# A change to a kernel

A Trainium2 kernel in raw Bass. Each change is traced through the code before it is run; then its result is given, and at the end why.

## The inputs

The reference program's inputs, by name, type and shape:

~~~text
x: float32 [8, 256, 256]
ctx_1024: float32 [8, 120, 256]
L0_xattn_Wq: float32 [256, 512]
L0_xattn_Wkv: float32 [256, 1024]
L0_xattn_null_kv: float32 [2, 64]
L0_xattn_ln_q_g: float32 [512]
L0_xattn_ln_q_b: float32 [512]
L0_xattn_ln_out_g: float32 [512]
L0_xattn_ln_out_b: float32 [512]
L0_xattn_Wout: float32 [512, 256]
L0_ffn_norm_weight: float32 [256]
L0_ffn_router_w: float32 [8, 256]
L0_ffn_router_b: float32 [8]
L0_ffn_fc1_w: float32 [8, 1024, 256]
L0_ffn_fc1_b: float32 [8, 1024]
L0_ffn_fc2_w: float32 [8, 256, 1024]
L0_ffn_fc2_b: float32 [8, 256]
~~~

## The kernel

This version passes the check below. Parts that the changes do not touch are left out, as marked.

~~~python
from contextlib import ExitStack
import concourse.bass as bass
from concourse import mybir
ALU = mybir.AluOpType
ACT = mybir.ActivationFunctionType
AX = mybir.AxisListType
F32 = mybir.dt.float32
F32R = mybir.dt.float32r
BF16 = mybir.dt.bfloat16
I32 = mybir.dt.int32
U32 = mybir.dt.uint32
P = 128
EPS = 1e-5
TOP_BIT = 30
FAR = 999.0
def steps(eng, n, stages, between=None):
    lag = max(l for l, _ in stages)
    head = lag + 2
    pairs = (n - max(0, *(-l for l, _ in stages)) - head) // 2
    def step(i):
        for l, stage in stages:
            if 0 <= i - l < n:
                stage(i - l, (i - l) % 2, (i - l) // 2)
    for i in range(head):
        step(i)
    if between:
        between()
    if pairs > 1:
        with eng.Fori(0, pairs) as j:
            for h in range(2):
                for l, stage in stages:
                    first = head + h - l
                    stage(2 * j + first, first % 2, j + first // 2)
    else:
        pairs = 0
    for i in range(head + 2 * pairs, n + lag):
        step(i)
def at_least(eng, sem, value):
    if isinstance(value, int) and value <= 0:
        return
    eng.wait_ge(sem, value)
def wait_apart(eng, sem, value, passes):
    at_least(eng, sem, value)
    if not isinstance(value, int):
        eng.sem_inc(passes)
def xattn_experts(nc, a, out, xn_dram):
    NB, NX, H = 8, 256, 256
    M = a["ctxT"].shape[-1]
    M1 = M + 1
    INNER = a["wq"].shape[-1]
    HEADS, HD = 8, INNER // 8
    C = INNER // P
    KH = H // P
    T = NB * NX
    NT = T // P
    E = a["w1T"].shape[0]
    FF = a["w1T"].shape[-1]
    FC = FF // P
    CAP = T // E
    CS = CAP // P
    ET = E * NT
    assert ET == P and CS == 2
    ctx = ExitStack()
    with ctx:
        def sb(name, shape, dt=F32):
            return ctx.enter_context(nc.sbuf_tensor(name, shape, dt))
        attention = ExitStack()
        def sba(name, shape, dt=F32):
            return attention.enter_context(nc.sbuf_tensor(name, shape, dt))
        def pb(name):
            return ctx.enter_context(nc.psum_tensor(name, [P, 512], F32))
        def sem(name):
            return ctx.enter_context(nc.semaphore(name))
        def sem2(name):
            return [sem(name + "_even"), sem(name + "_odd")]
        const = sb("const", [P, 5, P])
        ident, upper, group, before, ones = (const[:, i, :] for i in range(5))
        constb = sb("constb", [P, 4, P], BF16)
        identb, upperb, groupb, beforeb = (constb[:, i, :] for i in range(4))
        slots = sb("slots", [P, CAP])
        slotsb = sb("slotsb", [P, CAP], BF16)
        tokid = sb("tokid", [P, ET, 2])
        go = sb("go", [P, C])
        bo = sb("bo", [P, C])
        bout = sb("bout", [P, H])
        nw = sb("nw", [P, KH])
        rw = sb("rw", [P, KH, E])
        rb = sb("rb", [P, E])
        b1 = sb("b1", [P, E, FC])
        b2 = sb("b2", [P, E, H])
        nullk = sb("nullk", [P, C])
        nnullk = sb("nnullk", [P, C])
        mhalf = sb("mhalf", [P, 2])
        stat1 = sb("stat1", [P, 2, 6])
        mv1 = sb("mv1", [P, 2, 2])
        var1 = sb("var1", [P, 2, 1])
        r1 = sb("r1", [P, 2, 1])
        nm1 = sb("nm1", [P, 2, 1])
        x1 = sb("x1", [P, 2, H])
        xn = sb("xn", [P, 2, H])
# ... lines 101 to 135 left out
        wk = sba("wk", [P, KH, INNER])
        wv = sba("wv", [P, KH, INNER])
        wq = sba("wq", [P, KH, INNER])
        wo = sba("wo", [P, C, H])
        bow = sba("bow", [P, C, P])
        gq = sba("gq", [P, INNER])
        bq = sba("bq", [P, INNER])
        wqsum = sba("wqsum", [P, KH])
        wqmean = sba("wqmean", [P, KH])
        cT = sba("cT", [P, 2, KH, M])
        nkmax0 = sba("nkmax0", [P, 2, C])
        nkmax = sba("nkmax", [P, 2, C])
        nulld = sba("nulld", [P, 2, C])
        kexp = sba("kexp", [P, 2, C, M1])
        ksum = sba("ksum", [P, 2, C])
        krec = sba("krec", [P, 2, C])
        keT = sba("keT", [M1, INNER])
        vs = sba("vs", [M1, 2, INNER])
# ... lines 154 to 158 left out
        squares = sba("squares", [P, 2, INNER], BF16)
# ... lines 160 to 181 left out
        hm = sb("hm", [P, FC, CAP])
        hm_hi = sb("hm_hi", [P, FC, CAP], F32R)
        hm_lo = sb("hm_lo", [P, FC, CAP], F32R)
        yb = sb("yb", [P, 2, CS, H])
        ys = sb("ys", [P, 2, CS, H])
        bank = [pb(f"bank{i}") for i in range(8)]
        s_in = sem("s_in")
        s_mid = sem("s_mid")
        s_late = sem("s_late")
        s_prep = sem("s_prep")
        s_mean = sem("s_mean")
        s_null = sem("s_null")
        s_const = sem("s_const")
        s_ctx = sem2("s_ctx")
        s_k = sem("s_k")
        s_v = sem("s_v")
        s_kneg = sem("s_kneg")
        s_kexp = sem("s_kexp")
        s_vs = sem("s_vs")
        s_keT = sem("s_keT")
        s_keTs = sem("s_keTs")
# ... lines 203 to 260 left out
        s_hml = sem("s_hml")
        s_y = sem("s_y")
        s_yb = sem("s_yb")
        s_ys = sem("s_ys")
        s_sc = sem2("s_sc")
        s_pass_dve, s_pass_pool, s_pass_sp = sem("s_pass_dve"), sem("s_pass_pool"), sem("s_pass_sp")
        G = FC // 2
        def quarter(w, p, j):
            w = w[:] if p is None else w[:, p]
            rows, cols = w.shape[1], w.shape[2]
            if rows == KH:
                return w[:, j // 2, (j % 2) * (cols // 2):(j % 2 + 1) * (cols // 2)]
            return w[:, 2 * j:2 * j + 2, :]
        def bcast(ap, n):
            return ap.rearrange("(a n) -> a n", a=1).to_broadcast([P, n])
        PREP_BIAS = 1 + C
        PREP_GAIN = PREP_BIAS + 3 * KH + 1 + C
        PREP_DONE = PREP_GAIN + 1 + C + KH
        CONSTS = 9
        SM_PROB = 5
        ROUNDS = TOP_BIT // 2
        masks = bank[4][:, :].bitcast(BF16)
        SEL_RANKS, SEL_DONE = 2, 14
        def bit_counted(k):
            return 2 + 6 * k + 3
        BIT_MASKS = bit_counted(ROUNDS - 1) + 5
        early = ((wk[:], a["wk"]), (nullk[:], a["nullk"]), (wv[:], a["wv"]), (const[:], a["const"]))
        middle = ((wq[:], a["wq"]), (wo[:], a["wo"]), (go[:], a["go"]), (bo[:], a["bo"]), (nw[:], a["nw"]),
                  (rw[:], a["rw"]), (slots[:], bcast(a["slots"], CAP)), (tokid[:], a["tokid"]))
        late = ((gq[:], bcast(a["gq"], INNER)), (bq[:], bcast(a["bq"], INNER)), (rb[:], bcast(a["rb"], E)), (b1[:], a["b1"]),
                (b2[:].rearrange("p e h -> p (e h)"), bcast(a["b2"], E * H)),
                (more[:].rearrange("p k j -> p (k j)"), bcast(a["more"], 2 * TOP_BIT)))
        block = ctx.enter_context(nc.Block())
        @block.sync
        def _(sp):
            def ctx_load(b, p, r):
                wait_apart(sp, s_v, b - 1, s_pass_sp)
                sp.dma_start(cT[:, p], a["ctxT"][b]).then_inc(s_ctx[p], 16)
            def w_load(e, p, r):
                wait_apart(sp, s_w1l, 4 * e, s_pass_sp)
                sp.dma_start(w1[:], a["w1T"][e]).then_inc(s_w1, 16)
                wait_apart(sp, s_w2l, 4 * e, s_pass_sp)
                sp.dma_start(w2[:], a["w2T"][e]).then_inc(s_w2, 16)
            def x_load(t, p, r):
                wait_apart(sp, s_eps, 3 * (t - 1), s_pass_sp)
                wait_apart(sp, s_q, t - 1, s_pass_sp)
                sp.dma_start(xT[:, p], a["xT"][r][:, :, p * P:(p + 1) * P]).then_inc(s_x[p], 16)
                sp.dma_start(xs[:, p], a["x"][r][p * P:(p + 1) * P, :]).then_inc(s_x[p], 16)
            ctx_load(0, 0, 0)
            for dst, src in early:
                sp.dma_start(dst, src).then_inc(s_in, 16)
            for p in range(2):
                sp.dma_start(vs[M:M1, p, :], a["nullv"]).then_inc(s_null, 16)
            ctx_load(1, 1, 0)
            for dst, src in middle:
                sp.dma_start(dst, src).then_inc(s_mid, 16)
            for t in range(2):
                x_load(t, t, 0)
            for dst, src in late:
                sp.dma_start(dst, src).then_inc(s_late, 16)
            w_load(0, 0, 0)
            steps(sp, NB - 2, [(0, lambda b, p, r: ctx_load(b + 2, p, r + 1))])
            def xr_load(t, p, r):
                wait_apart(sp, s_x1, t - 1, s_pass_sp)
                sp.dma_start(xr[:, p], a["x"][r][p * P:(p + 1) * P, :]).then_inc(s_xr[p], 16)
            def x1_store(t, p, r):
                wait_apart(sp, s_x1, t + 1, s_pass_sp)
                sp.dma_start(out[r][p * P:(p + 1) * P, :], x1[:, p]).then_inc(s_x1st[p], 16)
            def xn_store(t, p, r):
                wait_apart(sp, s_xn, t + 1, s_pass_sp)
                sp.dma_start(xn_dram[r][p * P:(p + 1) * P, :], xn[:, p]).then_inc(s_xnst[p], 16)
            steps(sp, NT, [(0, lambda t, p, r: None if isinstance(t, int) and t < 2 else x_load(t, p, r)),
                           (5, xr_load), (7, x1_store), (8, xn_store)])
            steps(sp, E - 1, [(0, lambda e, p, r: w_load(e + 1, 1 - p, r + p))])
        @block.tensor
        def _(pe):
            K, V, TK, CKV = bank[0], bank[1], bank[2], bank[3]
            mean_q, mean_o, bias_o = bank[4], bank[5], bank[6]
            def k_and_v(b, p, r):
                pe.wait_ge(s_ctx[p], 16 * (r + 1))
                at_least(pe, s_kexp, b)
                for c in range(C):
                    for k in range(KH):
                        mm = pe.matmul(K[:, c * M:(c + 1) * M], wk[:, k, c * P:(c + 1) * P], cT[:, p, k, :],
                                       start=(k == 0), stop=(k == KH - 1))
                mm.then_inc(s_k, 1)
                at_least(pe, s_vs, b)
                for k in range(KH):
                    mm = pe.matmul(V[0:M, :], cT[:, p, k, :], wv[:, k, :], start=(k == 0), stop=(k == KH - 1))
                mm.then_inc(s_v, 1)
            def k_turn(b, p, r):
                pe.wait_ge(s_kexp, b + 1)
                at_least(pe, s_keTs, b)
                for c in range(C):
                    mm = pe.transpose(TK[0:M1, c * P:(c + 1) * P], kexp[:, p, c, :], ident)
                mm.then_inc(s_keT, 1)
            def k_times_v(b, p, r):
                pe.wait_ge(s_keTs, b + 1)
                pe.wait_ge(s_vs, b + 1)
                at_least(pe, s_kv, b)
                for c in range(C):
                    mm = pe.matmul(CKV[:, c * P:(c + 1) * P], keT[:, c * P:(c + 1) * P],
                                   vs[:, p, c * P:(c + 1) * P], start=True, stop=True)
                mm.then_inc(s_ctxkv, 1)
            def weight_means():
                pe.wait_ge(s_mid, 16 * len(middle))
                for k in range(KH):
                    mm = pe.matmul(mean_q[:, 0:INNER], ones, wq[:, k, :], start=(k == 0), stop=(k == KH - 1))
                mm.then_inc(s_mean, 1)
                pe.wait_ge(s_prep, PREP_BIAS)
                for c in range(C):
                    mm = pe.matmul(bias_o[:, 0:H], bow[:, c, :], wo[:, c, :], start=(c == 0), stop=(c == C - 1))
                mm.then_inc(s_mean, 1)
                pe.wait_ge(s_prep, PREP_GAIN)
                for c in range(C):
                    mm = pe.matmul(mean_o[:, 0:H], ones, wo[:, c, :], start=(c == 0), stop=(c == C - 1))
                mm.then_inc(s_mean, 1)
            pe.wait_ge(s_in, 16 * len(early))
            pe.wait_ge(s_null, 32)
            steps(pe, NB, [(1, k_turn), (0, k_and_v), (1, k_times_v)], weight_means)
            Q, O = bank[0:2], bank[2:4]
            TQ, TO, W, X = bank[4:8]
            def queries(t, p, r):
                pe.wait_ge(s_x[p], 32 * (r + 1))
                at_least(pe, s_u, t - 1)
                for k in range(KH):
                    mm = pe.matmul(Q[p][:, :], xT[:, p, k, :], wq[:, k, :], start=(k == 0), stop=(k == KH - 1))
                mm.then_inc(s_q, 1)
            def q_turn(t, p, r):
                pe.wait_ge(s_qe, t + 1)
                at_least(pe, s_qTs, t)
                for c in range(C):
                    mm = pe.transpose(TQ[:, c * P:(c + 1) * P], zq[:, p, c * P:(c + 1) * P], ident)
                mm.then_inc(s_qT, 1)
            def attend(t, p, r):
                pe.wait_ge(s_qTs, t + 1)
                if isinstance(t, int) and t < 2:
                    pe.wait_ge(s_kv, NB)
                at_least(pe, s_os, t - 1)
                for c in range(C):
                    mm = pe.matmul(O[p][:, c * P:(c + 1) * P], qT[:, c * P:(c + 1) * P], kv[:, r, c, :],
                                   start=True, stop=True)
                mm.then_inc(s_o, 1)
            def o_turn(t, p, r):
                pe.wait_ge(s_os, t + 1)
                at_least(pe, s_oTs, t)
                for c in range(C):
                    mm = pe.transpose(TO[:, c * P:(c + 1) * P], os_[:, p, c * P:(c + 1) * P], ident)
                mm.then_inc(s_oT, 1)
            def project(t, p, r):
                pe.wait_ge(s_oTs, t + 1)
                at_least(pe, s_x1, t)
                for c in range(C):
                    mm = pe.matmul(W[:, 0:H], oT[:, c * P:(c + 1) * P], wo[:, c, :],
                                   start=(c == 0), stop=(c == C - 1))
                mm.then_inc(s_w, 1)
            def xn_turn(t, p, r):
                pe.wait_ge(s_xn, t + 1)
                at_least(pe, s_logit, t)
                for k in range(KH):
                    mm = pe.transpose(X[:, k * P:(k + 1) * P], xn[:, p, k * P:(k + 1) * P], ident)
                mm.then_inc(s_xnT, 1)
            def route(t, p, r):
                pe.wait_ge(s_xnTs, t + 1)
                for k in range(KH):
                    mm = pe.matmul(X[:, H:H + E], xnT[:, k * P:(k + 1) * P], rw[:, k, :],
                                   start=(k == 0), stop=(k == KH - 1))
                mm.then_inc(s_lg, 1)
            pe.wait_ge(s_kexp, NB)
            pe.wait_ge(s_vs, NB)
            pe.wait_ge(s_prep, PREP_DONE)
            steps(pe, NT, [(4, o_turn), (0, queries), (7, xn_turn), (3, attend), (2, q_turn), (7, route),
                           (4, project)])
            SEL = bank[0]
            pe.wait_ge(s_sm, SM_PROB)
            pe.transpose(SEL[:, 0:P], prob[:].rearrange("p e t -> p (e t)"), ident).then_inc(s_pT, 1)
            for k in range(ROUNDS):
                pe.wait_ge(s_bit, bit_counted(k))
# ... lines 439 to 449 left out
            LIST, XE = bank[0], bank[1]
            HB, Y = bank[2:6], bank[6:8]
# ... lines 452 to 460 left out
            def xe_turn(e, p, r):
                pe.wait_ge(s_xe[p], 32 * (r + 1))
                at_least(pe, s_xes, 2 * KH * e)
                for s in range(CS):
                    for k in range(KH):
                        mm = pe.transpose(XE[:, k * CAP + s * P:k * CAP + (s + 1) * P],
                                          xe[:, p, s, k * P:(k + 1) * P], ident)
                mm.then_inc(s_xeT, 1)
# ... lines 469 to 496 left out
            steps(pe, E, [(0, lists), (1, first), (1, lambda e, p, r: second(0, e, p)), (0, xe_turn),
                          (1, lambda e, p, r: second(1, e, p))])
        @block.vector
        def _(dve):
            K, CKV = bank[0], bank[3]
            mean_q, mean_o, bias_o = bank[4], bank[5], bank[6]
            dve.wait_ge(s_in, 16 * len(early))
            dve.tensor_scalar(nnullk[:], nullk[:], -1.0, None, ALU.mult).then_inc(s_prep, 1)
            dve.wait_ge(s_prep, 1)
            def weights():
                dve.wait_ge(s_mid, 16 * len(middle))
                for c in range(C):
                    dve.tensor_scalar(bow[:, c, :], ones, bo[:, c:c + 1], float(H), ALU.mult, ALU.mult)\
                       .then_inc(s_prep, 1)
                for k in range(KH):
                    if k == 0:
                        dve.wait_ge(s_mean, 1)
                    dve.tensor_tensor(wq[:, k, :], wq[:, k, :], mean_q[:, 0:INNER], ALU.subtract)\
                       .then_inc(s_prep, 1)
                dve.wait_ge(s_prep, PREP_BIAS + KH)
                for k in range(KH):
                    dve.tensor_reduce(wqsum[:, k:k + 1], wq[:, k, :], AX.X, ALU.add).then_inc(s_prep, 1)
                dve.wait_ge(s_prep, PREP_BIAS + 2 * KH)
                dve.tensor_scalar(wqmean[:], wqsum[:], 1.0 / INNER, None, ALU.mult).then_inc(s_prep, 1)
                dve.wait_ge(s_prep, PREP_BIAS + 2 * KH + 1)
                for k in range(KH):
                    dve.tensor_scalar(wq[:, k, :], wq[:, k, :], wqmean[:, k:k + 1], None, ALU.subtract)\
                       .then_inc(s_prep, 1)
                dve.wait_ge(s_mean, 2)
                for c in range(C):
                    dve.tensor_scalar(wo[:, c, :], wo[:, c, :], go[:, c:c + 1], None, ALU.mult)\
                       .then_inc(s_prep, 1)
                dve.tensor_copy(bout[:], bias_o[:, 0:H]).then_inc(s_prep, 1)
                for k in range(KH):
                    dve.tensor_scalar(rw[:, k, :], rw[:, k, :], nw[:, k:k + 1], None, ALU.mult)\
                       .then_inc(s_prep, 1)
                dve.wait_ge(s_mean, 3)
                dve.wait_ge(s_prep, PREP_GAIN)
                for c in range(C):
                    dve.scalar_tensor_tensor(out=wo[:, c, :], in0=mean_o[:, 0:H], scalar=-float(H) / INNER,
                                             in1=wo[:, c, :], op0=ALU.mult, op1=ALU.add).then_inc(s_prep, 1)
            def k_max(b, p, r):
                dve.wait_ge(s_k, b + 1)
                at_least(dve, s_kexp, b - 1)
                dve.tensor_reduce(nkmax0[:, p, :], K[:, 0:C * M].rearrange("q (c m) -> q c m", c=C), AX.X,
                                  ALU.max, negate=True).then_inc(s_kneg, 1)
                dve.wait_ge(s_kneg, 3 * b + 1)
                dve.tensor_tensor(nkmax[:, p, :], nkmax0[:, p, :], nnullk[:], ALU.min).then_inc(s_kneg, 1)
                dve.wait_ge(s_kneg, 3 * b + 2)
                dve.tensor_tensor(nulld[:, p, :], nkmax[:, p, :], nullk[:], ALU.add).then_inc(s_kneg, 1)
            def kv_scale(b, p, r):
                if isinstance(b, int) and b == 0:
                    dve.wait_ge(s_const, CONSTS)
                dve.wait_ge(s_kexp, b + 1)
                dve.tensor_tensor(ksum[:, p, :], ksum[:, p, :], kexp[:, p, :, M], ALU.add).then_inc(s_ksum, 1)
                dve.wait_ge(s_ksum, 2 * b + 1)
                dve.reciprocal(krec[:, p, :], ksum[:, p, :]).then_inc(s_ksum, 1)
# ... lines 554 to 557 left out
                    ins = dve.scalar_tensor_tensor(
                        out=kv[part, b, :, part],
                        in0=CKV[part, :].rearrange("q (c d) -> q c d", c=C)[:, :, part], scalar=8.0,
                        in1=krec[part, p, :].unsqueeze(2).to_broadcast([HD, C, HD]),
                        op0=ALU.mult, op1=ALU.mult)
                ins.then_inc(s_kv, 1)
            steps(dve, NB, [(0, k_max), (1, kv_scale)], weights)
            Q, O = bank[0:2], bank[2:4]
            W, X = bank[6:8]
            heads = "q (h d) -> q h d"
            def x_stats(t, p, r):
                dve.wait_ge(s_x[p], 32 * (r + 1))
                dve.bn_stats(statx[:, p, :], xs[:, p, :]).then_inc(s_eps, 1)
            def x_aggr(t, p, r):
                wait_apart(dve, s_eps, 3 * t + 1, s_pass_dve)
                dve.bn_aggr(mvx[:, p, :], statx[:, p, :]).then_inc(s_eps, 1)
            def x_eps(t, p, r):
                dve.wait_ge(s_eps, 3 * t + 2)
                dve.tensor_scalar(epsx[:, p, :], mvx[:, p, 1:2], EPS, EPS, ALU.add, ALU.mult).then_inc(s_eps, 1)
            def q_var(t, p, r):
                dve.wait_ge(s_sq, t + 1)
                dve.wait_ge(s_eps, 3 * t + 3)
                at_least(dve, s_rq, t - 1)
                dve.scalar_tensor_tensor(out=varq[:, p, :], in0=sumsq[:, p, :], scalar=1.0 / INNER,
                                         in1=epsx[:, p, :], op0=ALU.mult, op1=ALU.add).then_inc(s_var, 1)
            def q_norm(t, p, r):
                dve.wait_ge(s_rq, t + 1)
                at_least(dve, s_qT, t - 1)
                dve.scalar_tensor_tensor(out=zq[:, p, :], in0=Q[p][:, :], scalar=rq[:, p, :], in1=gq[:],
                                         op0=ALU.mult, op1=ALU.mult).then_inc(s_u, 1)
            def q_max(t, p, r):
                dve.wait_ge(s_zb, t + 1)
                at_least(dve, s_qe, t - 1)
                dve.tensor_reduce(nqmax[:, p, :], zq[:, p, :].rearrange(heads, d=HD), AX.X, ALU.max, negate=True)\
                   .then_inc(s_qmax, 1)
            def q_rec(t, p, r):
                dve.wait_ge(s_qe, t + 1)
                dve.reciprocal(qrec[:, p, :], qsum[:, p, :]).then_inc(s_qrec, 1)
            def o_scale(t, p, r):
                dve.wait_ge(s_o, t + 1)
                dve.wait_ge(s_qrec, t + 1)
                at_least(dve, s_oT, t - 1)
                at_least(dve, s_ro, t - 1)
                dve.tensor_tensor(os_[:, p, :].rearrange(heads, d=HD), O[p][:, :].rearrange(heads, d=HD),
                                  qrec[:, p, :].unsqueeze(2).to_broadcast([P, HEADS, HD]), ALU.mult)\
                   .then_inc(s_os, 1)
            def o_stats(t, p, r):
                dve.wait_ge(s_os, t + 1)
                dve.bn_stats(stato[:, p, :], os_[:, p, :]).then_inc(s_ostat, 1)
            def o_aggr(t, p, r):
                wait_apart(dve, s_ostat, 3 * t + 1, s_pass_dve)
                dve.bn_aggr(mvo[:, p, :], stato[:, p, :]).then_inc(s_ostat, 1)
            def o_var(t, p, r):
                dve.wait_ge(s_ostat, 3 * t + 2)
                dve.tensor_scalar(varo[:, p, :], mvo[:, p, 1:2], EPS, None, ALU.add).then_inc(s_ostat, 1)
# ... lines 613 to 621 left out
            def x1_stats(t, p, r):
                dve.wait_ge(s_x1, t + 1)
                dve.bn_stats(stat1[:, p, :], x1[:, p, :]).then_inc(s_x1stat, 1)
            def x1_aggr(t, p, r):
                wait_apart(dve, s_x1stat, 3 * t + 1, s_pass_dve)
                dve.bn_aggr(mv1[:, p, :], stat1[:, p, :]).then_inc(s_x1stat, 1)
            def x1_var(t, p, r):
                dve.wait_ge(s_x1stat, 3 * t + 2)
                dve.tensor_scalar(var1[:, p, :], mv1[:, p, 1:2], 1.0 + EPS, EPS * EPS, ALU.mult, ALU.add)\
                   .then_inc(s_x1stat, 1)
            def take_logits(t, p, r):
                dve.wait_ge(s_lg, t + 1)
                dve.tensor_tensor(logit[:, :, t], X[:, H:H + E],
                                  rb[:], ALU.add).then_inc(s_logit, 1)
# ... lines 636 to 693 left out
            def one_hots(e, tiles):
                at_least(dve, s_il, e)
                for t in tiles:
                    dve.tensor_scalar(onehot[:, t, :], slotsb[:], slot[:, bass.ds(e * NT + t, 1)], None,
                                      ALU.is_equal).then_inc(s_oh, 1)
            def take_fields(e, p, r):
                at_least(dve, s_il, e)
                dve.tensor_copy(fields[:], list5[:, bass.ds(e * NT, NT), :]).then_inc(s_oh, 1)
# ... lines 702 to 730 left out
            LIST, XE, Y = bank[0], bank[1], bank[6:8]
# ... lines 732 to 741 left out
            def split_xe(e, p, r):
# ... lines 743 to 747 left out
                for k in range(KH):
                    dve.wait_ge(s_xes, 2 * KH * e + k + 1)
                    dve.scalar_tensor_tensor(out=xeT_lo[:, k, :], in0=XE[:, k * CAP:(k + 1) * CAP],
                                             scalar=nw[:, k:k + 1], in1=xeT_hi[:, k, :].bitcast(F32),
                                             op0=ALU.mult, op1=ALU.subtract).then_inc(s_xes, 1)
            def split_hm(e, g):
                dve.wait_ge(s_hmh, G * e + g + 1)
                dve.tensor_tensor(hm_lo[:, 2 * g:2 * g + 2, :], hm[:, 2 * g:2 * g + 2, :],
                                  hm_hi[:, 2 * g:2 * g + 2, :].bitcast(F32), ALU.subtract).then_inc(s_hml, 1)
            def w1_low(e, p, r):
                if isinstance(e, int) and e < 2:
                    return
                for j in range(4):
                    dve.wait_ge(s_w1h, 4 * e + j + 1)
                    dve.tensor_tensor(quarter(w1_lo, p, j), quarter(w1, None, j),
                                      quarter(w1_hi, p, j).bitcast(F32), ALU.subtract).then_inc(s_w1l, 1)
            def add_bias(s, e, p):
                dve.wait_ge(s_y, CS * e + s + 1)
                if s == 0:
                    at_least(dve, s_ys, CS * (e - 1))
                dve.tensor_tensor(yb[:, p, s, :], Y[s][:, 0:H], b2[:, e, :], ALU.add).then_inc(s_yb, 1)
            stages = [(0, take_lists)]
            for g in range(G):
# ... lines 771 to 778 left out
        def _(act):
            K, V, TK = bank[0], bank[1], bank[2]
            def k_exp(b, p, r):
                act.wait_ge(s_kneg, 3 * (b + 1))
                at_least(act, s_keT, b - 1)
                at_least(act, s_ksum, 2 * (b - 1))
                for c in range(C):
                    act.activation(kexp[:, p, c, 0:M], K[:, c * M:(c + 1) * M], ACT.Exp,
                                   bias=nkmax[:, p, c:c + 1], accum_out=ksum[:, p, c:c + 1])
                act.activation(kexp[:, p, :, M], nulld[:, p, :], ACT.Exp).then_inc(s_kexp, 1)
            def v_copy(b, p, r):
                act.wait_ge(s_v, b + 1)
                at_least(act, s_ctxkv, b - 1)
                act.activation(vs[0:M, p, :], V[0:M, :], ACT.Copy).then_inc(s_vs, 1)
            def keT_copy(b, p, r):
                act.wait_ge(s_keT, b + 1)
                at_least(act, s_ctxkv, b)
                act.activation(keT[:], TK[0:M1, :], ACT.Copy).then_inc(s_keTs, 1)
            act.wait_ge(s_null, 32)
            steps(act, NB, [(1, keT_copy), (0, k_exp), (0, v_copy)])
            Q = bank[0:2]
            TQ, TO, W, X = bank[4:8]
            def q_squares(t, p, r):
                act.wait_ge(s_q, t + 1)
                at_least(act, s_var, t - 1)
                act.activation(squares[:, p, :], Q[p][:, :], ACT.Square, accum_out=sumsq[:, p, :]).then_inc(s_sq, 1)
            def q_exp(t, p, r):
                act.wait_ge(s_qmax, t + 1)
                at_least(act, s_qrec, t - 1)
                for h in range(HEADS):
                    part = zq[:, p, h * HD:(h + 1) * HD]
                    ins = act.activation(part, part, ACT.Exp, bias=nqmax[:, p, h:h + 1],
                                         accum_out=qsum[:, p, h:h + 1])
                ins.then_inc(s_qe, 1)
            def qT_copy(t, p, r):
                act.wait_ge(s_qT, t + 1)
                at_least(act, s_o, t)
                act.activation(qT[:], TQ[:, :], ACT.Copy).then_inc(s_qTs, 1)
            def oT_copy(t, p, r):
                act.wait_ge(s_oT, t + 1)
                at_least(act, s_w, t)
                act.activation(oT[:], TO[:, :], ACT.Copy).then_inc(s_oTs, 1)
            def xn_scale(t, p, r):
                act.wait_ge(s_r1, 2 * (t + 1))
                act.wait_ge(s_x1, t + 1)
                at_least(act, s_xnT, t - 1)
                at_least(act, s_xnst[p], 16 * r)
                act.activation(xn[:, p, :], x1[:, p, :], ACT.Identity, bias=nm1[:, p, :], scale=r1[:, p, :]).then_inc(s_xn, 1)
            def xnT_copy(t, p, r):
                act.wait_ge(s_xnT, t + 1)
                at_least(act, s_lg, t)
                act.activation(xnT[:], X[:, 0:H], ACT.Copy).then_inc(s_xnTs, 1)
            steps(act, NT, [(2, q_exp), (4, oT_copy), (7, xnT_copy), (0, q_squares), (6, xn_scale),
                            (2, qT_copy)])
            act.wait_ge(s_sm, 2)
            act.activation(prob[:], logit[:], ACT.Exp).then_inc(s_lexp, 1)
            def w1_high(e, p, r):
                for j in range(4):
                    if j == 0:
                        act.wait_ge(s_w1, 16 * (e + 1))
                        at_least(act, s_h, G * (e - 1))
                    act.activation(quarter(w1_hi, p, j), quarter(w1, None, j), ACT.Copy).then_inc(s_w1h, 1)
            def w2_high(e, p, r):
                for j in range(4):
                    if j == 0:
                        act.wait_ge(s_w2, 16 * (e + 1))
                        at_least(act, s_y, CS * (e - 1))
                    act.activation(quarter(w2_hi, p, j), quarter(w2, None, j), ACT.Copy).then_inc(s_w2h, 1)
            for e in range(2):
                w1_high(e, e, 0)
                w2_high(e, e, 0)
            HB = bank[2:6]
            def gelu(e, g):
                act.wait_ge(s_h, G * e + g + 1)
                at_least(act, s_hml, G * (e - 1) + g + 1)
                for f in range(2 * g, 2 * g + 2):
                    ins = act.activation(hm[:, f, :], HB[g % 4][:, (f % 2) * CAP:(f % 2 + 1) * CAP], ACT.Gelu,
                                         bias=b1[:, bass.ds(e, 1), f])
                ins.then_inc(s_hm, 1)
            def hm_high(e, g):
                act.wait_ge(s_hm, G * e + g + 1)
                if g == 0:
                    at_least(act, s_y, CS * e)
                act.activation(hm_hi[:, 2 * g:2 * g + 2, :], hm[:, 2 * g:2 * g + 2, :], ACT.Copy)\
                   .then_inc(s_hmh, 1)
            def weigh(e, p, r):
                for s in range(CS):
                    act.wait_ge(s_yb, CS * e + s + 1)
                    if s == 0:
                        at_least(act, s_sc[p], 32 * r)
                    act.activation(ys[:, p, s, :], yb[:, p, s, :], ACT.Copy, scale=ge[:, p, s:s + 1])\
                       .then_inc(s_ys, 1)
            def later(split):
                return lambda e, p, r: None if isinstance(e, int) and e < 2 else split(e, p, r)
# ... lines 873 to 876 left out
            steps(act, E, stages)
        @block.gpsimd
        def _(pool):
            pool.memset(mhalf[:], -0.5).then_inc(s_const, 1)
            pool.memset(count[:, 0:1], float(P)).then_inc(s_const, 1)
            pool.memset(kv[:], 0.0).then_inc(s_const, 1)
            pool.wait_ge(s_in, 16 * len(early))
            for i in range(4):
                pool.tensor_copy(constb[:, i, :], const[:, i, :]).then_inc(s_const, 1)
            pool.wait_ge(s_mid, 16 * len(middle))
            pool.tensor_copy(slotsb[:], slots[:]).then_inc(s_const, 1)
            pool.tensor_copy(list5[:, :, 0:2], tokid[:]).then_inc(s_const, 1)
            def q_root(t, p, r):
                pool.wait_ge(s_var, t + 1)
                at_least(pool, s_u, t - 1)
                pool.tensor_tensor(rq[:, p, :], varq[:, p, :], mhalf[:, 0:1], ALU.pow).then_inc(s_rq, 1)
            def q_bias(t, p, r):
                pool.wait_ge(s_u, t + 1)
                pool.tensor_tensor(zq[:, p, :], zq[:, p, :], bq[:], ALU.add).then_inc(s_zb, 1)
            def o_root(t, p, r):
                pool.wait_ge(s_ostat, 3 * (t + 1))
                at_least(pool, s_x1, t - 1)
                pool.tensor_tensor(ro[:, p, :], varo[:, p, :], mhalf[:, 0:1], ALU.pow).then_inc(s_ro, 1)
            def x_bias(t, p, r):
                pool.wait_ge(s_xr[p], 16 * (r + 1))
                pool.tensor_tensor(xr[:, p, :], xr[:, p, :], bout[:], ALU.add).then_inc(s_xb, 1)
            def x1_root(t, p, r):
                pool.wait_ge(s_x1stat, 3 * (t + 1))
                at_least(pool, s_xn, t - 1)
                pool.tensor_tensor(r1[:, p, :], var1[:, p, :], mhalf[:, 0:1], ALU.pow).then_inc(s_r1, 1)
                wait_apart(pool, s_r1, 2 * t + 1, s_pass_pool)
                pool.tensor_scalar(nm1[:, p, :], mv1[:, p, 0:1], r1[:, p, :], -1.0, ALU.mult, ALU.mult)\
                    .then_inc(s_r1, 1)
            pool.wait_ge(s_late, 16 * len(late))
            pool.wait_ge(s_const, CONSTS)
            pool.wait_ge(s_prep, PREP_DONE)
            steps(pool, NT, [(1, q_root), (1, q_bias), (5, x1_root), (4, x_bias), (3, o_root)])
            xn_rows = xn_dram.rearrange("b n h -> (b n) h")
            out_rows = out.rearrange("b n h -> (b n) h")
            def gather(e, p, r):
                at_least(pool, s_xeT, e - 1)
                wait_apart(pool, s_idx, 4 * (e + 1), s_pass_pool)
                for s in range(CS):
                    pool.indirect_dma_start(
                        xe[:, p, s, :], None, xn_rows,
                        bass.IndirectOffsetOnAxis(ap=idx[:, p, s:s + 1].bitcast(U32), axis=0)).then_inc(s_xe[p], 16)
# ... lines 923 to 932 left out
            def w1_low(e, p, j):
                pool.wait_ge(s_w1h, 4 * e + j + 1)
                pool.tensor_tensor(quarter(w1_lo, p, j), quarter(w1, None, j), quarter(w1_hi, p, j).bitcast(F32),
                                   ALU.subtract).then_inc(s_w1l, 1)
            def w2_low(e, p, r):
                for j in range(4):
                    pool.wait_ge(s_w2h, 4 * e + j + 1)
                    pool.tensor_tensor(quarter(w2_lo, p, j), quarter(w2, None, j),
                                       quarter(w2_hi, p, j).bitcast(F32), ALU.subtract).then_inc(s_w2l, 1)
# ... lines 942 to 952 left out
def build(nc, args, out):
    xn_dram = nc.dram_tensor("xn_rows", (8, 256, 256), F32, kind="Internal").ap()
    xattn_experts(nc, args, out, xn_dram)
def kernel(**inputs):
# ... lines 957 to 964 left out
    const = _np.stack([_np.eye(128), part[:, None] < part[None, :], same,
                       same & (tile_of[:, None] < tile_of[None, :]), _np.full((128, 128), 1 / 256)], 1)
    tokid = _np.stack([_np.broadcast_to(part[:, None], (128, 128)),
                       _np.broadcast_to(128 * tile_of[None, :], (128, 128))], 2)
    more = _np.array([[j << (28 - 2 * k) for j in range(4)] for k in range(15)], _np.int32).reshape(-1)
    wkv = i["L0_xattn_Wkv"]
    def rows(w):
        return w.reshape(-1, 128, w.shape[-1]).transpose(1, 0, 2)
    named = {
# ... lines 974 to 979 left out
        "nullk": _np.tile(i["L0_xattn_null_kv"][0], 2)[:, None].repeat(4, 1),
        "nullv": _np.tile(i["L0_xattn_null_kv"][1], 8)[None, :],
# ... lines 982 to 987 left out
        "rw": rows(i["L0_ffn_router_w"].T),
        "rb": i["L0_ffn_router_b"],
        "w1T": i["L0_ffn_fc1_w"].transpose(0, 2, 1).reshape(8, 2, 128, 1024).transpose(0, 2, 1, 3),
        "b1": i["L0_ffn_fc1_b"].reshape(8, 8, 128).transpose(2, 0, 1),
        "w2T": i["L0_ffn_fc2_w"].transpose(0, 2, 1).reshape(8, 8, 128, 256).transpose(0, 2, 1, 3),
        "b2": i["L0_ffn_fc2_b"].reshape(-1),
        "const": const.astype(_np.float32),
        "tokid": tokid.astype(_np.float32),
        "slots": _np.arange(256, dtype=_np.float32),
        "more": more,
    }
    nc = _bacc.Bacc("TRN2", target_bir_lowering=False, num_devices=1)
    arrays, args = {}, {}
    for name, value in named.items():
        value = _np.ascontiguousarray(value)
        arrays[f"in_{name}_dram"] = value
        args[name] = nc.dram_tensor(f"in_{name}_dram", value.shape, _mybir.dt.from_np(value.dtype),
                                    kind="ExternalInput").ap()
    out = nc.dram_tensor("out_0_dram", (8, 256, 256), F32, kind="ExternalOutput").ap()
# ... lines 1007 to 1010 left out
~~~

## The check

Each version is built for the chip and then run in the instruction-level simulator with its race detector on. The run must end, and the outputs must be finite and agree with the reference within bounds. A version can fail by a data race, a semaphore race, a deadlock, NaN or inf, wrong values, a read of memory that it has not written, or a refusal by the build. The simulator fills memory that was never written with NaN and refuses most reads of bytes that still belong to an earlier tile.

## Change 1, to the kernel above

~~~diff
--- before.py
+++ after.py
@@ -13,18 +13,19 @@
 EPS = 1e-5
 TOP_BIT = 30
 FAR = 999.0
-def steps(eng, n, stages, between=None):
+def steps(eng, n, stages, extra={}):
     lag = max(l for l, _ in stages)
     head = lag + 2
     pairs = (n - max(0, *(-l for l, _ in stages)) - head) // 2
+    assert all(i < head or i >= head + 2 * max(pairs, 0) for i in extra)
     def step(i):
         for l, stage in stages:
             if 0 <= i - l < n:
                 stage(i - l, (i - l) % 2, (i - l) // 2)
+        if i in extra:
+            extra[i]()
     for i in range(head):
         step(i)
-    if between:
-        between()
     if pairs > 1:
         with eng.Fori(0, pairs) as j:
             for h in range(2):
@@ -59,6 +60,7 @@
     CAP = T // E
     CS = CAP // P
     ET = E * NT
+    AHEAD = 3
     assert ET == P and CS == 2
     ctx = ExitStack()
     with ctx:
@@ -73,8 +75,10 @@
             return ctx.enter_context(nc.semaphore(name))
         def sem2(name):
             return [sem(name + "_even"), sem(name + "_odd")]
+        ident_ = sb("ident", [P, P])
+        ident = ident_[:]
         const = sb("const", [P, 5, P])
-        ident, upper, group, before, ones = (const[:, i, :] for i in range(5))
+        ones = const[:, 4, :]
         constb = sb("constb", [P, 4, P], BF16)
         identb, upperb, groupb, beforeb = (constb[:, i, :] for i in range(4))
         slots = sb("slots", [P, CAP])
@@ -91,6 +95,7 @@
         nullk = sb("nullk", [P, C])
         nnullk = sb("nnullk", [P, C])
         mhalf = sb("mhalf", [P, 2])
+        warm = sb("warm", [P, 1])
         stat1 = sb("stat1", [P, 2, 6])
         mv1 = sb("mv1", [P, 2, 2])
         var1 = sb("var1", [P, 2, 1])
@@ -142,7 +147,7 @@
         bq = sba("bq", [P, INNER])
         wqsum = sba("wqsum", [P, KH])
         wqmean = sba("wqmean", [P, KH])
-        cT = sba("cT", [P, 2, KH, M])
+        cT = sba("cT", [P, 2 + AHEAD, KH, M])
         nkmax0 = sba("nkmax0", [P, 2, C])
         nkmax = sba("nkmax", [P, 2, C])
         nulld = sba("nulld", [P, 2, C])
@@ -185,14 +190,18 @@
         yb = sb("yb", [P, 2, CS, H])
         ys = sb("ys", [P, 2, CS, H])
         bank = [pb(f"bank{i}") for i in range(8)]
-        s_in = sem("s_in")
+        s_wk = sem("s_wk")
+        s_wv = sem("s_wv")
+        s_ident = sem("s_ident")
         s_mid = sem("s_mid")
         s_late = sem("s_late")
         s_prep = sem("s_prep")
         s_mean = sem("s_mean")
-        s_null = sem("s_null")
+        s_wqsum = sem("s_wqsum")
+        s_wqc = sem("s_wqc")
         s_const = sem("s_const")
         s_ctx = sem2("s_ctx")
+        s_ctx_first = [sem(f"s_ctx_first{b}") for b in range(AHEAD)]
         s_k = sem("s_k")
         s_v = sem("s_v")
         s_kneg = sem("s_kneg")
@@ -264,6 +273,8 @@
         s_ys = sem("s_ys")
         s_sc = sem2("s_sc")
         s_pass_dve, s_pass_pool, s_pass_sp = sem("s_pass_dve"), sem("s_pass_pool"), sem("s_pass_sp")
+        def ctx_of(b, p):
+            return cT[:, 2 + b if isinstance(b, int) and b < AHEAD else p]
         G = FC // 2
         def quarter(w, p, j):
             w = w[:] if p is None else w[:, p]
@@ -274,8 +285,9 @@
         def bcast(ap, n):
             return ap.rearrange("(a n) -> a n", a=1).to_broadcast([P, n])
         PREP_BIAS = 1 + C
-        PREP_GAIN = PREP_BIAS + 3 * KH + 1 + C
-        PREP_DONE = PREP_GAIN + 1 + C + KH
+        PREP_MEAN = PREP_BIAS + KH + 1
+        PREP_GAIN = PREP_MEAN + C
+        PREP_DONE = PREP_GAIN + 1 + KH + C
         CONSTS = 9
         SM_PROB = 5
         ROUNDS = TOP_BIT // 2
@@ -284,18 +296,19 @@
         def bit_counted(k):
             return 2 + 6 * k + 3
         BIT_MASKS = bit_counted(ROUNDS - 1) + 5
-        early = ((wk[:], a["wk"]), (nullk[:], a["nullk"]), (wv[:], a["wv"]), (const[:], a["const"]))
         middle = ((wq[:], a["wq"]), (wo[:], a["wo"]), (go[:], a["go"]), (bo[:], a["bo"]), (nw[:], a["nw"]),
-                  (rw[:], a["rw"]), (slots[:], bcast(a["slots"], CAP)), (tokid[:], a["tokid"]))
+                  (rw[:], a["rw"]), (const[:], a["const"]), (slots[:], bcast(a["slots"], CAP)), (tokid[:], a["tokid"]))
         late = ((gq[:], bcast(a["gq"], INNER)), (bq[:], bcast(a["bq"], INNER)), (rb[:], bcast(a["rb"], E)), (b1[:], a["b1"]),
                 (b2[:].rearrange("p e h -> p (e h)"), bcast(a["b2"], E * H)),
                 (more[:].rearrange("p k j -> p (k j)"), bcast(a["more"], 2 * TOP_BIT)))
         block = ctx.enter_context(nc.Block())
         @block.sync
         def _(sp):
-            def ctx_load(b, p, r):
-                wait_apart(sp, s_v, b - 1, s_pass_sp)
-                sp.dma_start(cT[:, p], a["ctxT"][b]).then_inc(s_ctx[p], 16)
+            def ctx_load(b):
+                if b >= AHEAD + 2:
+                    sp.wait_ge(s_v, b - 1)
+                into = ctx_of(b, b % 2)
+                sp.dma_start(into, a["ctxT"][b]).then_inc(s_ctx_first[b] if b < AHEAD else s_ctx[b % 2], 16)
             def w_load(e, p, r):
                 wait_apart(sp, s_w1l, 4 * e, s_pass_sp)
                 sp.dma_start(w1[:], a["w1T"][e]).then_inc(s_w1, 16)
@@ -306,20 +319,26 @@
                 wait_apart(sp, s_q, t - 1, s_pass_sp)
                 sp.dma_start(xT[:, p], a["xT"][r][:, :, p * P:(p + 1) * P]).then_inc(s_x[p], 16)
                 sp.dma_start(xs[:, p], a["x"][r][p * P:(p + 1) * P, :]).then_inc(s_x[p], 16)
-            ctx_load(0, 0, 0)
-            for dst, src in early:
-                sp.dma_start(dst, src).then_inc(s_in, 16)
+            ctx_load(0)
+            sp.dma_start(wk[:], a["wk"]).then_inc(s_wk, 16)
+            sp.dma_start(nullk[:], a["nullk"]).then_inc(s_wk, 16)
+            sp.dma_start(ident, a["ident"]).then_inc(s_ident, 16)
+            sp.dma_start(wv[:], a["wv"]).then_inc(s_wv, 16)
             for p in range(2):
-                sp.dma_start(vs[M:M1, p, :], a["nullv"]).then_inc(s_null, 16)
-            ctx_load(1, 1, 0)
+                sp.dma_start(vs[M:M1, p, :], a["nullv"]).then_inc(s_wv, 16)
+            ctx_load(1)
+            ctx_load(2)
             for dst, src in middle:
                 sp.dma_start(dst, src).then_inc(s_mid, 16)
+            for b in range(3, AHEAD + 2):
+                ctx_load(b)
             for t in range(2):
                 x_load(t, t, 0)
             for dst, src in late:
                 sp.dma_start(dst, src).then_inc(s_late, 16)
+            for b in range(AHEAD + 2, NB):
+                ctx_load(b)
             w_load(0, 0, 0)
-            steps(sp, NB - 2, [(0, lambda b, p, r: ctx_load(b + 2, p, r + 1))])
             def xr_load(t, p, r):
                 wait_apart(sp, s_x1, t - 1, s_pass_sp)
                 sp.dma_start(xr[:, p], a["x"][r][p * P:(p + 1) * P, :]).then_inc(s_xr[p], 16)
@@ -337,18 +356,28 @@
             K, V, TK, CKV = bank[0], bank[1], bank[2], bank[3]
             mean_q, mean_o, bias_o = bank[4], bank[5], bank[6]
             def k_and_v(b, p, r):
-                pe.wait_ge(s_ctx[p], 16 * (r + 1))
+                if isinstance(b, int) and b == 0:
+                    pe.wait_ge(s_wk, 32)
+                if isinstance(b, int) and b < AHEAD:
+                    pe.wait_ge(s_ctx_first[b], 16)
+                else:
+                    pe.wait_ge(s_ctx[p], 16 * (r - 1 + p))
                 at_least(pe, s_kexp, b)
                 for c in range(C):
                     for k in range(KH):
-                        mm = pe.matmul(K[:, c * M:(c + 1) * M], wk[:, k, c * P:(c + 1) * P], cT[:, p, k, :],
+                        mm = pe.matmul(K[:, c * M:(c + 1) * M], wk[:, k, c * P:(c + 1) * P], ctx_of(b, p)[:, k, :],
                                        start=(k == 0), stop=(k == KH - 1))
                 mm.then_inc(s_k, 1)
+                if isinstance(b, int) and b == 0:
+                    pe.wait_ge(s_wv, 48)
                 at_least(pe, s_vs, b)
                 for k in range(KH):
-                    mm = pe.matmul(V[0:M, :], cT[:, p, k, :], wv[:, k, :], start=(k == 0), stop=(k == KH - 1))
+                    mm = pe.matmul(V[0:M, :], ctx_of(b, p)[:, k, :], wv[:, k, :], start=(k == 0),
+                                   stop=(k == KH - 1))
                 mm.then_inc(s_v, 1)
             def k_turn(b, p, r):
+                if isinstance(b, int) and b == 0:
+                    pe.wait_ge(s_ident, 16)
                 pe.wait_ge(s_kexp, b + 1)
                 at_least(pe, s_keTs, b)
                 for c in range(C):
@@ -362,22 +391,23 @@
                     mm = pe.matmul(CKV[:, c * P:(c + 1) * P], keT[:, c * P:(c + 1) * P],
                                    vs[:, p, c * P:(c + 1) * P], start=True, stop=True)
                 mm.then_inc(s_ctxkv, 1)
-            def weight_means():
+            def query_mean():
                 pe.wait_ge(s_mid, 16 * len(middle))
                 for k in range(KH):
                     mm = pe.matmul(mean_q[:, 0:INNER], ones, wq[:, k, :], start=(k == 0), stop=(k == KH - 1))
                 mm.then_inc(s_mean, 1)
+            def bias_row():
                 pe.wait_ge(s_prep, PREP_BIAS)
                 for c in range(C):
                     mm = pe.matmul(bias_o[:, 0:H], bow[:, c, :], wo[:, c, :], start=(c == 0), stop=(c == C - 1))
                 mm.then_inc(s_mean, 1)
+            def output_mean():
                 pe.wait_ge(s_prep, PREP_GAIN)
                 for c in range(C):
                     mm = pe.matmul(mean_o[:, 0:H], ones, wo[:, c, :], start=(c == 0), stop=(c == C - 1))
                 mm.then_inc(s_mean, 1)
-            pe.wait_ge(s_in, 16 * len(early))
-            pe.wait_ge(s_null, 32)
-            steps(pe, NB, [(1, k_turn), (0, k_and_v), (1, k_times_v)], weight_means)
+            steps(pe, NB, [(1, k_turn), (0, k_and_v), (1, k_times_v)],
+                  {1: query_mean, 2: bias_row, NB: output_mean})
             Q, O = bank[0:2], bank[2:4]
             TQ, TO, W, X = bank[4:8]
             def queries(t, p, r):
@@ -408,6 +438,8 @@
                     mm = pe.transpose(TO[:, c * P:(c + 1) * P], os_[:, p, c * P:(c + 1) * P], ident)
                 mm.then_inc(s_oT, 1)
             def project(t, p, r):
+                if isinstance(t, int) and t == 0:
+                    pe.wait_ge(s_prep, PREP_DONE)
                 pe.wait_ge(s_oTs, t + 1)
                 at_least(pe, s_x1, t)
                 for c in range(C):
@@ -428,7 +460,7 @@
                 mm.then_inc(s_lg, 1)
             pe.wait_ge(s_kexp, NB)
             pe.wait_ge(s_vs, NB)
-            pe.wait_ge(s_prep, PREP_DONE)
+            pe.wait_ge(s_wqc, KH)
             steps(pe, NT, [(4, o_turn), (0, queries), (7, xn_turn), (3, attend), (2, q_turn), (7, route),
                            (4, project)])
             SEL = bank[0]
@@ -500,40 +532,34 @@
         def _(dve):
             K, CKV = bank[0], bank[3]
             mean_q, mean_o, bias_o = bank[4], bank[5], bank[6]
-            dve.wait_ge(s_in, 16 * len(early))
+            dve.wait_ge(s_wk, 32)
             dve.tensor_scalar(nnullk[:], nullk[:], -1.0, None, ALU.mult).then_inc(s_prep, 1)
             dve.wait_ge(s_prep, 1)
-            def weights():
+            def bias_operands():
                 dve.wait_ge(s_mid, 16 * len(middle))
                 for c in range(C):
-                    dve.tensor_scalar(bow[:, c, :], ones, bo[:, c:c + 1], float(H), ALU.mult, ALU.mult)\
+                    dve.tensor_scalar(bow[:, c, :], ones, bo[:, c:c + 1], float(NX), ALU.mult, ALU.mult)\
                        .then_inc(s_prep, 1)
+            def centre_queries():
+                dve.wait_ge(s_mean, 1)
                 for k in range(KH):
-                    if k == 0:
-                        dve.wait_ge(s_mean, 1)
                     dve.tensor_tensor(wq[:, k, :], wq[:, k, :], mean_q[:, 0:INNER], ALU.subtract)\
                        .then_inc(s_prep, 1)
-                dve.wait_ge(s_prep, PREP_BIAS + KH)
-                for k in range(KH):
-                    dve.tensor_reduce(wqsum[:, k:k + 1], wq[:, k, :], AX.X, ALU.add).then_inc(s_prep, 1)
-                dve.wait_ge(s_prep, PREP_BIAS + 2 * KH)
-                dve.tensor_scalar(wqmean[:], wqsum[:], 1.0 / INNER, None, ALU.mult).then_inc(s_prep, 1)
-                dve.wait_ge(s_prep, PREP_BIAS + 2 * KH + 1)
-                for k in range(KH):
-                    dve.tensor_scalar(wq[:, k, :], wq[:, k, :], wqmean[:, k:k + 1], None, ALU.subtract)\
-                       .then_inc(s_prep, 1)
+            def gain_output():
+                dve.wait_ge(s_wqsum, 1 + KH)
+                dve.tensor_scalar(wqmean[:], wqsum[:], -1.0 / INNER, None, ALU.mult).then_inc(s_prep, 1)
                 dve.wait_ge(s_mean, 2)
                 for c in range(C):
                     dve.tensor_scalar(wo[:, c, :], wo[:, c, :], go[:, c:c + 1], None, ALU.mult)\
                        .then_inc(s_prep, 1)
+            def centre_output():
                 dve.tensor_copy(bout[:], bias_o[:, 0:H]).then_inc(s_prep, 1)
                 for k in range(KH):
                     dve.tensor_scalar(rw[:, k, :], rw[:, k, :], nw[:, k:k + 1], None, ALU.mult)\
                        .then_inc(s_prep, 1)
                 dve.wait_ge(s_mean, 3)
-                dve.wait_ge(s_prep, PREP_GAIN)
-                for c in range(C):
-                    dve.scalar_tensor_tensor(out=wo[:, c, :], in0=mean_o[:, 0:H], scalar=-float(H) / INNER,
+                for c in range(C):
+                    dve.scalar_tensor_tensor(out=wo[:, c, :], in0=mean_o[:, 0:H], scalar=-float(NX) / INNER,
                                              in1=wo[:, c, :], op0=ALU.mult, op1=ALU.add).then_inc(s_prep, 1)
             def k_max(b, p, r):
                 dve.wait_ge(s_k, b + 1)
@@ -561,7 +587,8 @@
                         in1=krec[part, p, :].unsqueeze(2).to_broadcast([HD, C, HD]),
                         op0=ALU.mult, op1=ALU.mult)
                 ins.then_inc(s_kv, 1)
-            steps(dve, NB, [(0, k_max), (1, kv_scale)], weights)
+            steps(dve, NB, [(0, k_max), (1, kv_scale)],
+                  {1: bias_operands, 2: centre_queries, NB - 1: gain_output, NB: centre_output})
             Q, O = bank[0:2], bank[2:4]
             W, X = bank[6:8]
             heads = "q (h d) -> q h d"
@@ -794,8 +821,20 @@
                 act.wait_ge(s_keT, b + 1)
                 at_least(act, s_ctxkv, b)
                 act.activation(keT[:], TK[0:M1, :], ACT.Copy).then_inc(s_keTs, 1)
-            act.wait_ge(s_null, 32)
-            steps(act, NB, [(1, keT_copy), (0, k_exp), (0, v_copy)])
+            def sum_query_rows():
+                act.wait_ge(s_prep, PREP_BIAS + KH)
+                for k in range(KH):
+                    act.activation(squares[:, k, :], wq[:, k, :], ACT.Copy, accum_out=wqsum[:, k:k + 1])\
+                       .then_inc(s_wqsum, 1)
+            def centre_query_rows():
+                act.wait_ge(s_prep, PREP_MEAN)
+                for k in range(KH):
+                    act.activation(wq[:, k, :], wq[:, k, :], ACT.Identity, bias=wqmean[:, k:k + 1])\
+                       .then_inc(s_wqc, 1)
+            act.wait_ge(s_const, 1)
+            act.activation(warm[:], mhalf[:, 0:1], ACT.Exp).then_inc(s_wqsum, 1)
+            steps(act, NB, [(1, keT_copy), (0, k_exp), (0, v_copy)],
+                  {2: sum_query_rows, NB: centre_query_rows})
             Q = bank[0:2]
             TQ, TO, W, X = bank[4:8]
             def q_squares(t, p, r):
@@ -880,10 +919,9 @@
             pool.memset(mhalf[:], -0.5).then_inc(s_const, 1)
             pool.memset(count[:, 0:1], float(P)).then_inc(s_const, 1)
             pool.memset(kv[:], 0.0).then_inc(s_const, 1)
-            pool.wait_ge(s_in, 16 * len(early))
+            pool.wait_ge(s_mid, 16 * len(middle))
             for i in range(4):
                 pool.tensor_copy(constb[:, i, :], const[:, i, :]).then_inc(s_const, 1)
-            pool.wait_ge(s_mid, 16 * len(middle))
             pool.tensor_copy(slotsb[:], slots[:]).then_inc(s_const, 1)
             pool.tensor_copy(list5[:, :, 0:2], tokid[:]).then_inc(s_const, 1)
             def q_root(t, p, r):
@@ -991,6 +1029,7 @@
         "b1": i["L0_ffn_fc1_b"].reshape(8, 8, 128).transpose(2, 0, 1),
         "w2T": i["L0_ffn_fc2_w"].transpose(0, 2, 1).reshape(8, 8, 128, 256).transpose(0, 2, 1, 3),
         "b2": i["L0_ffn_fc2_b"].reshape(-1),
+        "ident": _np.eye(128, dtype=_np.float32),
         "const": const.astype(_np.float32),
         "tokid": tokid.astype(_np.float32),
         "slots": _np.arange(256, dtype=_np.float32),
~~~

### Trace

1. The diff, in order.
 - `steps`: `between` becomes `extra`, a dict of trips, with an assert.
 - Buffers: new `ident_` [P,P] and `warm` [P,1]; names `upper`, `group`, `before` dropped; `cT` grows from 2 to 5 slots.
 - Semaphores: `s_in` and `s_null` go; `s_wk`, `s_wv`, `s_ident`, `s_wqsum`, `s_wqc` and three `s_ctx_first` arrive; `ctx_of` picks a slot; the PREP constants change.
 - SP: `const` moves to `middle`; context loads are unrolled.
 - PE: new waits in `k_and_v` and `k_turn`; weight means split over trips 1, 2, 8 (banks 4, 6, 5); `PREP_DONE` moves into `project`, `s_wqc` before the second phase.
 - DVE: `weights` split over trips 1, 2, 7, 8.
 - ACT: a warm Exp; query row sums and centring.
 - Pool: one wait on `s_mid` before `constb`. Host: `ident` is added.

2. Do the extra trips run? For NB=8 and lag 1, head=3 and pairs=(8-3)//2=2. The head runs 0..2, the Fori covers 3..6, the tail `range(7, 9)` runs 7 and 8. Keys 1, 2, 7, 8 all fall outside the Fori, so the assert holds and each extra runs once.

3. Do context slots and counts match? Loads 0, 1, 2 go to slots 2, 3, 4, each with its own semaphore. Loads 3, 5, 7 go to slot 1 (`s_ctx[1]` 16, 32, 48), and 4, 6 to slot 0 (16, 32). PE trips 0..2 have integer b and take the first branch. In the loop b=3 has p=1, r=1: 16*(1-1+1)=16. b=4 has p=0, r=2: 16. b=5: r=2, 32. b=6: r=3, 32. The tail b=7: r=3, 48. All match, and `ctx_of` returns `p` for a loop expression as it does for SP's b of 3 or more.

4. Can a context slot be overwritten early, or two loads share a count? Load 5 waits `s_v >= 4`, meaning batch 3's V matmul is done; that matmul follows PE's wait for load 3's full 16. Load 6 waits 5 and load 7 waits 6. The Trainium skill's DMA page warns that two DMAs in flight on one semaphore can fill each other's count; here the earlier one has been consumed first. `s_wk` is waited at its total 32 and `s_wv` at its total 48, so neither has a partial wait.

5. Who covers removed waits on `s_in` and `s_null`? `wk` and `nullk`: `s_wk` 32 on PE and DVE. `wv` and the two `vs` null rows: `s_wv` 48 before V of batch 0, ahead of `k_times_v`. ACT writes `vs[0:M]`, disjoint from row M, and its `s_v` wait comes later than `s_wv` anyway. `ident`: `s_ident` 16 in `k_turn(0)`, which precedes every printed transpose. `ones`: PE and DVE wait `s_mid` for 9 loads, and Pool waits the same before `constb`. No printed line uses `upper`, `group` or `before`; left-out lines cannot be judged.

6. Count `s_prep`, with C=4, KH=2. nnullk 1; bow 5 = `PREP_BIAS`; wq subtractions 7; wqmean 8 = `PREP_MEAN`; wo gains 12 = `PREP_GAIN`; bout 13, rw 15, wo centring 19 = 12+1+2+4 = `PREP_DONE`. All increments are DVE's, and its queue is strict FIFO. `s_wqsum` is warm 1 plus 2 sums = 3 = `1 + KH`, all by ACT.

7. Is there a cycle at trip 1 or 2? PE trip 1 finishes `k_times_v(0)` before waiting `s_mid`, which SP reaches unconditionally. DVE `kv_scale(0)` waits `s_const` 9; Pool needs only `s_mid`: 3+4+2 = 9. DVE then makes bow. PE trip 2 does k_turn(1), k_and_v(2), k_times_v(1), then waits 5, available from DVE trip 1. ACT trip 2 does its three stages, then waits 7. DVE reaches 7 after k_max(2), kv_scale(1) and `s_mean >= 1`; those need only ACT's trip-2 stages and PE's, already issued. No cycle.

8. Trips 7 and 8: DVE trip 7 waits `s_wqsum` 3 and `s_mean` 2, both from trip 2. PE trip 8 waits 12, given at DVE trip 7. DVE trip 8 does kv_scale(7), which PE's k_times_v(7) feeds before `output_mean`, then waits `s_mean` 3. ACT trip 8 waits 8. SP's loads 5..7 need only `s_v`, and the tiles blocked behind them are expert weights. All progress.

9. The `dve.wait_ge(s_prep, PREP_GAIN)` before centring `wo` is removed. Is the same-engine read of `wo` now stale? The DVE page says the drain does not protect such a read. DVE waits `s_mean >= 3`, whose increment follows PE's own wait of `s_prep >= PREP_GAIN`. The gain writes are therefore complete through PE, and PE's reads of `wo` are complete too. The earlier gain write follows `s_mean` 2, after `bias_row` read raw `wo`.

10. Who touches `wq`? PE reads it, `s_mean` 1; DVE subtracts, count 7; ACT reads for sums; DVE takes `wqmean` at `s_wqsum` 3; ACT waits 8 and rewrites; PE waits `s_wqc` 2 before `queries`. The sign: `wqmean` uses -1/INNER and Identity adds it as bias, equal to the old subtraction. The scratch `squares` is bf16, but the accumulator sums fp32 results, so `wqsum` keeps precision. `squares[:, k]` has two slots and KH=2; the next write there waits `s_q`, behind `s_wqc`.

11. PE now enters phase two before `PREP_DONE`. Which banks collide? `queries` uses banks 0 and 1: K readers are closed by `s_kexp` 8 (DVE reads precede through `s_kneg`), V by `s_vs` 8. `q_turn` uses bank 4: DVE's mean_q reads precede count 7, hence `s_wqc`. `attend` waits `s_kv` 8 for banks 2 and 3. `o_turn(0)` writes bank 5, where DVE reads `mean_o`; it sits before `project(0)` and its `PREP_DONE`. However it waits `s_os >= 1`, incremented by `o_scale(0)`, queued on DVE behind all of `centre_output`, and ACT/DVE are strict FIFO. Furthermore `o_scale(0)` needs `s_qrec`, from `s_qe`, `s_zb`, `s_u` and `s_rq`, and Pool produces `s_rq` only after its own `PREP_DONE` wait. That closes bank 5 by semaphores as well.

12. Bank 6: `project(0)` runs in trip 4 of a head of 9, so t is an integer and the `PREP_DONE` wait is emitted; it also covers centred `wo`. `route(0)` at trip 7 reads `rw` after it. Pool's read of `bout` keeps its own wait.

13. Warm read: `mhalf` is Pool's first memset and `s_const >= 1` its first increment; per-core FIFO with an all-core join keeps later memsets from counting first. ACT takes SBUF in and out, legal. `float(NX)` equals `float(H)`, both 256.

14. Space: three cT slots add 24*M bytes, about 3 KB at most, plus 512 for `ident`. The total cannot be formed. If expert buffers reuse attention space, the printed expert writes by ACT follow `s_sm` 2 and the Exp; the router logits behind that need the last tile's projection, so moved addresses meet no live attention read there.

15. Weighing: counts, slots and signs agree, and no printed wait closes a cycle. The riskiest new access is PE's bank 5 write in `o_turn(0)` against DVE's `mean_o` reads; `pe.wait_ge(s_os, t + 1)` closes it, through Pool's `pool.wait_ge(s_prep, PREP_DONE)`. Residual risk lies in left-out uses of dropped names and the SBUF total. The forecast is a pass.

Verdict before the run: it passes the check (chance of passing: 88 in 100).

### Result

The version passed the check.

## Why change 1 passed

A near version failed with a semaphore race:

~~~text
SemaphoreRace: PE (I-344) waits for semaphore $111 s_ctx_odd >= 16, which can be met by SP (I-59) (incremented it to 16) and also by SP (I-70) (incremented it to 32): on hardware the wait may pass after either.
~~~

From that version to this one:

~~~diff
--- before.py
+++ after.py
@@ -202,4 +202,5 @@
         s_const = sem("s_const")
         s_ctx = sem2("s_ctx")
+        s_ctx_first = [sem(f"s_ctx_first{b}") for b in range(AHEAD)]
         s_k = sem("s_k")
         s_v = sem("s_v")
@@ -307,5 +308,6 @@
                 if b >= AHEAD + 2:
                     sp.wait_ge(s_v, b - 1)
-                sp.dma_start(ctx_of(b, b % 2), a["ctxT"][b]).then_inc(s_ctx[b % 2], 16)
+                into = ctx_of(b, b % 2)
+                sp.dma_start(into, a["ctxT"][b]).then_inc(s_ctx_first[b] if b < AHEAD else s_ctx[b % 2], 16)
             def w_load(e, p, r):
                 wait_apart(sp, s_w1l, 4 * e, s_pass_sp)
@@ -357,5 +359,8 @@
                 if isinstance(b, int) and b == 0:
                     pe.wait_ge(s_wk, 32)
-                pe.wait_ge(s_ctx[p], 16 * (r + 1))
+                if isinstance(b, int) and b < AHEAD:
+                    pe.wait_ge(s_ctx_first[b], 16)
+                else:
+                    pe.wait_ge(s_ctx[p], 16 * (r - 1 + p))
                 at_least(pe, s_kexp, b)
                 for c in range(C):
~~~

The place most likely to break is the context prefetch. In `ctx_load`, `if b >= AHEAD + 2:` leaves loads 0 to 4 without any wait, so loads 1 and 3 can be in flight together.

The near version gave both `s_ctx[b % 2]`. PE's wait for batch 1, `s_ctx_odd >= 16`, could then be met by either SP load. That is the message: I-59 brings the semaphore to 16 and I-70 to 32; by the code these are loads 1 and 3, the first two that raise `s_ctx[1]`. The message does not name the even loads 0, 2 and 4.

Here loads 0, 1 and 2 each increment their own `s_ctx_first[b]`. The odd semaphore carries loads 3, 5 and 7, and the even one carries loads 4 and 6. Before load 5, SP waits `s_v >= 4`. PE raises that only after batch 3, whose `k_and_v` already waited for 16. Loads 6 and 7 are held the same way. `16 * (r - 1 + p)` gives 16, 16, 32, 32, 48 for batches 3 to 7.

The deciding rule is behind the message: an increment that a wait does not count, but that can fill the count in place of one it does, must be ordered after the wait or after the increments that the wait counts. The Trainium skill's DMA page gives the chip reason: engine completions of a later DMA can fill the earlier one's count. The passing run itself proves nothing about the chip.

The trace in hindsight. Steps 3 and 4 decided it: they matched every wait count and found each parity semaphore's earlier load consumed before the next is issued. Step 15 ranked bank 5 as the greater risk, but steps 3 and 4 had already closed the context loads.

A statement in step 8 is false: "the tiles blocked behind them are expert weights". SP also issues `x_load` from t = 2, `xr_load`, `x1_store` and `xn_store` after loads 5 to 7. No cycle follows, since those loads wait only on `s_v`, up to 6.

The result settles, for this check, the doubts in steps 14 and 15 about the space total and the left-out uses of `upper`, `group` and `before`. Step 14's view of buffer reuse rested on a supposition about left-out lines.

To carry over. When a change issues more DMA loads ahead, list for each semaphore the loads that can be in flight together. If any wait is for less than the total of those loads, order each later load after the wait for the earlier one's full count or after the earlier one's increments, or give it its own semaphore. Loads waited for only at their total, as on `s_mid`, `s_wk` and `s_wv`, may share one.
